# A change to a kernel

A Trainium2 kernel in Tile for eight cores. Each change is traced through the code before it is run; then its result is given, and at the end why.

## The inputs

From the reference program:

~~~python
kernel_name = 'mk_cond_seq_d2_seqx_r4_ef5251'
~~~

The reference program's inputs, by name, type and shape, before any split over the cores:

~~~text
x: bfloat16 [64, 64, 256]
cond_1024: bfloat16 [64, 256]
L0_cond_W_qkv: bfloat16 [256, 768]
L0_cond_b_qkv: bfloat16 [768]
L0_cond_W_proj: bfloat16 [256, 256]
L0_cond_b_proj: bfloat16 [256]
L0_cond_W_fc1: bfloat16 [256, 1024]
L0_cond_b_fc1: bfloat16 [1024]
L0_cond_W_fc2: bfloat16 [1024, 256]
L0_cond_b_fc2: bfloat16 [256]
L0_cond_W_ada: bfloat16 [256, 1536]
L0_cond_b_ada: bfloat16 [1536]
L1_cond_w_proj: bfloat16 [512, 256]
L1_cond_b_proj: bfloat16 [512]
L1_cond_rms_weight: bfloat16 [256]
~~~

## The kernel

This version passes the check below. Lines that stand in the diff are not repeated here, as marked.

~~~python
import concourse.tile as tile
# ... lines 2 to 7 stand in the diff
NT = 4
MAGIC = 12582912.0
def input_shard_spec():
    dp = ("core_a", "core_b", "hbm")
    return {"x": (dp, None, None), "cond_1024": (dp, None)}
def kernel(tc: tile.TileContext, ins: dict, outs: list) -> None:
# ... lines 14 to 219 stand in the diff
                T.transpose(p[:, k, :], z[:, 128 * k : 128 * k + 128], ident[:])
            return p
        def modT(z, sc, t):
            p = transpose256(z)
            h = wp.tile([128, 2, 128], BF, name="hT")
            V.tensor_tensor(
                h[:].rearrange("p k (b n) -> p k b n", b=2),
                p[:].rearrange("p k (b n) -> p k b n", b=2),
                sc[:, :, 2 * t : 2 * t + 2].unsqueeze(3).to_broadcast([128, 2, 2, 64]),
# ... lines 229 to 239 stand in the diff
                    T.matmul(
                        pq[:, m, :], w_qkv[:, k, 128 * m : 128 * m + 128], hT[:, k, :],
                        start=(k == 0), stop=(k == 1),
                    )
            qT = wp.tile([128, 2, 128], BF, name="qT")
# ... lines 245 to 251 stand in the diff
            for v in range(4):
                S.activation(kv[:, v, :, :], pq[:, 2:4, :], ACT.Copy, scale=mask[:, v : v + 1])
            pv = ps([128, 2, 8, 16])
            for b in range(2):
                for par in range(2):
                    for k in range(2):
                        wv = w_qkv[:, k, 512:768].rearrange("p (j a d) -> p j a d", a=2, d=16)[:, :, par, :]
                        T.matmul(
# ... lines 260 to 305 stand in the diff
            V.tensor_tensor(
# ... lines 307 to 370 stand in the diff
~~~

## The check

Each version is built for the chip and then run in the instruction-level simulator with its race detector on. The run must end, and the outputs must be finite and agree with the reference within bounds. A version can fail by a data race, a semaphore race, a deadlock, NaN or inf, wrong values, a read of memory that it has not written, or a refusal by the build. The simulator fills memory that was never written with NaN and refuses most reads of bytes that still belong to an earlier tile. Tile gives a tile its slot at its first write; tiles of one tag take their slots in the order in which the code first writes them, while other ready work may be reordered; a deadlock over slots is found when the kernel is built.

## Change 1, to the kernel above

~~~diff
--- before.py
+++ after.py
@@ -2,6 +2,7 @@
 from concourse import mybir
 BF = mybir.dt.bfloat16
 F32 = mybir.dt.float32
+U32 = mybir.dt.uint32
 ALU = mybir.AluOpType
 ACT = mybir.ActivationFunctionType
 AX = mybir.AxisListType
@@ -14,206 +15,207 @@
     nc = tc.nc
     V, S, T, G = nc.vector, nc.scalar, nc.tensor, nc.gpsimd
     out = outs[0]
-    with tc.sbuf_pool(name="const", bufs=1) as cp, tc.sbuf_pool(name="work", bufs=2) as wp, tc.psum_pool(
-        name="ps", bufs=6
+    with tc.sbuf_pool(name="const", bufs=1) as cp, tc.sbuf_pool(name="work", bufs=3) as wp, tc.psum_pool(
+        name="ps", bufs=4
     ) as pp, tc.psum_pool(name="psl", bufs=1) as pl:
         def ps(shape, dt=F32):
             return pp.tile(shape, dt, name="s")
-        c_sb = cp.tile([8, 256], BF, name="c_sb")
-        nc.sync.dma_start(out=c_sb[:], in_=ins["cond_1024"][:, :])
-        x_sb = cp.tile([128, NT, 256], BF, name="x_sb")
-        xin = ins["x"][:, :, :].rearrange("(t b) n f -> t (b n) f", b=2)
-        for t in range(NT):
-            nc.sync.dma_start(out=x_sb[:, t, :], in_=xin[t])
-        w_ada = cp.tile([128, 2, 1536], BF, name="w_ada")
-        ada_in = ins["L0_cond_W_ada"][:, :].rearrange("(k p) f -> p k f", p=128)
-        nc.sync.dma_start(out=w_ada[:, :, 0:512], in_=ada_in[:, :, 0:512])
-        def load_w(name, cols, kt, eng=nc.sync):
-            w = cp.tile([128, kt, cols], BF, name="w_" + name)
-            eng.dma_start(out=w[:], in_=ins[name][:, :].rearrange("(k p) f -> p k f", p=128))
-            return w
-        w_qkv = load_w("L0_cond_W_qkv", 768, 2)
-        nc.sync.dma_start(out=w_ada[:, :, 512:1536], in_=ada_in[:, :, 512:1536])
-        w_pr = load_w("L0_cond_W_proj", 256, 2)
-        w_f1 = load_w("L0_cond_W_fc1", 1024, 2)
-        w_f2 = load_w("L0_cond_W_fc2", 256, 8)
-        w_l1 = load_w("L1_cond_w_proj", 256, 4)
-        def load_row(name, n):
-            r = cp.tile([1, n], BF, name="r_" + name)
-            G.dma_start(out=r[:], in_=ins[name][:].unsqueeze(0))
-            return r
-        r_ada = load_row("L0_cond_b_ada", 1536)
-        r_qkv = load_row("L0_cond_b_qkv", 768)
-        r_pr = load_row("L0_cond_b_proj", 256)
-        r_f1 = load_row("L0_cond_b_fc1", 1024)
-        r_f2 = load_row("L0_cond_b_fc2", 256)
-        bl1 = cp.tile([8, 512], BF, name="bl1")
-        G.dma_start(out=bl1[:], in_=ins["L1_cond_b_proj"][:].partition_broadcast(8))
-        rms8 = cp.tile([8, 256], BF, name="rms8")
-        G.dma_start(out=rms8[:], in_=ins["L1_cond_rms_weight"][:].partition_broadcast(8))
         ident = cp.tile([128, 128], BF, name="ident")
         V.memset(ident[:], 1.0)
         G.affine_select(
             out=ident[:], in_=ident[:], pattern=[[-1, 128]], base=0, channel_multiplier=1,
             compare_op=ALU.is_equal, fill=0.0,
         )
-        ones = cp.tile([1, 128], BF, name="ones")
+        ones = cp.tile([1, 8], BF, name="ones")
         V.memset(ones[:], 1.0)
+        mhalf = cp.tile([128, 4], F32, name="mhalf")
+        V.memset(mhalf[:], -0.5)
+        ones32 = cp.tile([128, 128], F32, name="ones32")
+        V.memset(ones32[:], 1.0)
+        c_sb = cp.tile([8, 256], BF, name="c_sb")
+        nc.sync.dma_start(out=c_sb[:], in_=ins["cond_1024"][:, :])
+        x_sb = cp.tile([128, NT, 256], BF, name="x_sb")
+        xin = ins["x"][:, :, :].rearrange("(t b) n f -> (b n) t f", b=2)
+        nc.sync.dma_start(out=x_sb[:, 0:2, :], in_=xin[:, 0:2, :])
+        w_ada = cp.tile([128, 2, 1536], BF, name="w_ada")
+        ada_in = ins["L0_cond_W_ada"][:, :].rearrange("(k p) f -> p k f", p=128)
+        nc.sync.dma_start(out=w_ada[:, :, 0:512], in_=ada_in[:, :, 0:512])
+        nc.sync.dma_start(out=x_sb[:, 2:4, :], in_=xin[:, 2:4, :])
+        def load_w(name, cols, kt, eng=nc.sync):
+            w = cp.tile([128, kt, cols], BF, name="w_" + name)
+            eng.dma_start(out=w[:], in_=ins[name][:, :].rearrange("(k p) f -> p k f", p=128))
+            return w
+        def load_row(name, n, eng):
+            r = cp.tile([1, n], BF, name="r_" + name)
+            eng.dma_start(out=r[:], in_=ins[name][:].unsqueeze(0))
+            return r
+        r_ada = load_row("L0_cond_b_ada", 1536, nc.scalar)
+        r_qkv = load_row("L0_cond_b_qkv", 768, nc.scalar)
+        w_qkv = load_w("L0_cond_W_qkv", 768, 2)
+        w_l1 = load_w("L1_cond_w_proj", 256, 4)
+        nc.sync.dma_start(out=w_ada[:, :, 512:1536], in_=ada_in[:, :, 512:1536])
+        w_pr = load_w("L0_cond_W_proj", 256, 2)
+        w_f1 = load_w("L0_cond_W_fc1", 1024, 2)
+        w_f2 = load_w("L0_cond_W_fc2", 256, 8)
         mask = cp.tile([128, 4], F32, name="mask")
         V.tensor_reduce(
             mask[:], ident[:].rearrange("p (r v i) -> p v r i", r=2, v=4), axis=AX.XY, op=ALU.add
         )
-        sel = cp.tile([16, 16, 64], BF, name="sel")
-        G.tensor_copy(sel[:], ident[0:16, 0:16].unsqueeze(2).to_broadcast([16, 16, 64]))
-        sel8 = cp.tile([8, 8, 64], BF, name="sel8")
-        G.tensor_copy(sel8[:], ident[0:8, 0:8].unsqueeze(2).to_broadcast([8, 8, 64]))
-        mhalf = cp.tile([128, 1], F32, name="mhalf")
-        V.memset(mhalf[:], -0.5)
-        ones32 = cp.tile([128, 128], F32, name="ones32")
-        V.memset(ones32[:], 1.0)
-        vbk = []
-        for t in range(NT):
-            vt = cp.tile([128, 2, 8, 2, 17], BF, name=f"vblk{t}")
-            G.memset(vt[:], 0.0)
-            G.memset(vt[0:64, :, :, 0, 16:17], 1.0)
-            G.memset(vt[64:128, :, :, 1, 16:17], 1.0)
-            vbk.append(vt)
-        th = cp.tile([8, 256], F32, name="th")
-        S.activation(th[:], c_sb[:], ACT.Tanh, scale=0.5)
-        sil = cp.tile([8, 256], F32, name="sil")
-        V.scalar_tensor_tensor(sil[:], th[:], 1.0, c_sb[:], op0=ALU.add, op1=ALU.mult)
-        silb = cp.tile([8, 256], BF, name="silb")
-        V.tensor_scalar(silb[:], sil[:], 0.5, None, op0=ALU.mult)
-        p = ps([128, 2, 8], BF)
-        for k in range(2):
-            T.transpose(p[:, k, :], silb[:, 128 * k : 128 * k + 128], ident[0:8, 0:8])
-        silT = cp.tile([128, 2, 8], BF, name="silT")
-        V.tensor_copy(silT[:], p[:])
-        def adaT(ms):
-            p = ps([128, len(ms), 8])
-            for i, m in enumerate(ms):
+        sel = cp.tile([128, 16, 64], BF, name="sel")
+        vbf = cp.tile([128, NT * 544], BF, name="vbk")
+        G.memset(vbf[:].bitcast(U32), 0)
+        vbk = vbf[:].rearrange("p (t b j a d) -> p t b j a d", t=NT, b=2, j=8, a=2, d=17)
+        for par in range(2):
+            G.memset(vbk[64 * par : 64 * par + 64, :, :, :, par, 16:17].rearrange("p t b j o -> p (t b j) o"), 1.0)
+        G.tensor_copy(sel[:], ident[:, 0:16].unsqueeze(2).to_broadcast([128, 16, 64]))
+        sel8 = cp.tile([128, 8, 64], BF, name="sel8")
+        G.tensor_copy(sel8[:], ident[:, 0:8].unsqueeze(2).to_broadcast([128, 8, 64]))
+        pb = cp.tile([128, 256], BF, name="pb")
+        b1 = cp.tile([128, 1024], BF, name="b1")
+        b2 = cp.tile([128, 256], BF, name="b2")
+        G.memset(pb[:].bitcast(U32), 0)
+        G.memset(b1[:].bitcast(U32), 0)
+        G.memset(b2[:].bitcast(U32), 0)
+        nm = [cp.tile([128, 128], BF, name=f"nm{i}") for i in range(2)]
+        for n in nm:
+            G.memset(n[:].bitcast(U32), 0)
+        r_pr = load_row("L0_cond_b_proj", 256, G)
+        r_f1 = load_row("L0_cond_b_fc1", 1024, G)
+        G.dma_start(out=b2[0:8, :], in_=ins["L0_cond_b_fc2"][:].partition_broadcast(8))
+        bl1 = cp.tile([8, 512], BF, name="bl1")
+        G.dma_start(out=bl1[:], in_=ins["L1_cond_b_proj"][:].partition_broadcast(8))
+        rms8 = cp.tile([8, 256], BF, name="rms8")
+        G.dma_start(out=rms8[:], in_=ins["L1_cond_rms_weight"][:].partition_broadcast(8))
+        gate = cp.tile([128, NT, 2, 256], BF, name="gate")
+        ab = cp.tile([128, NT, 2, 256], BF, name="ab")
+        def token_rows(dst, rows):
+            for t in range(NT):
+                for b in range(2):
+                    i = 2 * t + b
+                    nc.sync.dma_start(
+                        out=dst[64 * b : 64 * b + 64, t, :, :].rearrange("p g f -> p (g f)"),
+                        in_=rows[i : i + 1, :, :].rearrange("p g f -> p (g f)").unsqueeze(1).to_broadcast([1, 64, 512]),
+                    )
+        K = {}
+        def setup():
+            th = cp.tile([8, 256], F32, name="th")
+            S.activation(th[:], c_sb[:], ACT.Tanh, scale=0.5)
+            sil = cp.tile([8, 256], F32, name="sil")
+            V.scalar_tensor_tensor(sil[:], th[:], 1.0, c_sb[:], op0=ALU.add, op1=ALU.mult)
+            silb = cp.tile([8, 256], BF, name="silb")
+            V.tensor_scalar(silb[:], sil[:], 0.5, None, op0=ALU.mult)
+            p = ps([128, 2, 8], BF)
+            for k in range(2):
+                T.transpose(p[:, k, :], silb[:, 128 * k : 128 * k + 128], ident[0:8, 0:8])
+            silT = cp.tile([128, 2, 8], BF, name="silT")
+            V.tensor_copy(silT[:], p[:])
+            def adaT(ms):
+                p = ps([128, len(ms), 8])
+                for i, m in enumerate(ms):
+                    f = slice(128 * m, 128 * m + 128)
+                    for k in range(2):
+                        T.matmul(p[:, i, :], w_ada[:, k, f], silT[:, k, :], start=(k == 0), stop=False)
+                    T.matmul(p[:, i, :], r_ada[:, f], ones[:], start=False, stop=True)
+                return p
+            p = adaT([0, 1, 2, 3])
+            s1p = cp.tile([128, 2, 8], F32, name="s1p")
+            V.tensor_scalar(s1p[:], p[:, 2:4, :], 1.0, None, op0=ALU.add)
+            sh1 = cp.tile([128, 2, 8], BF, name="sh1")
+            V.tensor_copy(sh1[:], p[:, 0:2, :])
+            K["s1p"] = s1p
+            p = ps([128, 4, 8])
+            for i, m in enumerate([0, 1, 4, 5]):
                 f = slice(128 * m, 128 * m + 128)
                 for k in range(2):
-                    T.matmul(p[:, i, :], w_ada[:, k, f], silT[:, k, :], start=(k == 0), stop=False)
-                T.matmul(p[:, i, :], r_ada[:, f], ones[:, 0:8], start=False, stop=True)
-            return p
-        p = adaT([0, 1, 2, 3])
-        sh1 = cp.tile([128, 2, 8], BF, name="sh1")
-        V.tensor_copy(sh1[:], p[:, 0:2, :])
-        s1p = cp.tile([128, 2, 8], F32, name="s1p")
-        V.tensor_scalar(s1p[:], p[:, 2:4, :], 1.0, None, op0=ALU.add)
-        p = ps([128, 4, 8])
-        for i, m in enumerate([0, 1, 4, 5]):
-            f = slice(128 * m, 128 * m + 128)
-            for k in range(2):
-                T.matmul(p[:, i, :], w_qkv[:, k, f], sh1[:, k, :], start=(k == 0), stop=False)
-            T.matmul(p[:, i, :], r_qkv[:, f], ones[:, 0:8], start=False, stop=True)
-        qb = cp.tile([128, 2, 8], F32, name="qb")
-        V.tensor_copy(qb[:], p[:, 0:2, :])
-        vb = cp.tile([128, 2, 8], BF, name="vb")
-        V.tensor_copy(vb[:], p[:, 2:4, :])
-        p = ps([8, 256])
-        for k in range(2):
-            T.matmul(p[:], vb[:, k, :], w_pr[:, k, :], start=(k == 0), stop=False)
-        T.matmul(p[:], ones[:, 0:8], r_pr[:], start=False, stop=True)
-        pb = cp.tile([8, 256], BF, name="pb")
-        S.copy(pb[:], p[:])
-        p = adaT([6, 7, 8, 9])
-        sh2 = cp.tile([128, 2, 8], BF, name="sh2")
-        V.tensor_copy(sh2[:], p[:, 0:2, :])
-        s2p = cp.tile([128, 2, 8], F32, name="s2p")
-        V.tensor_scalar(s2p[:], p[:, 2:4, :], 1.0, None, op0=ALU.add)
-        b1 = cp.tile([8, 1024], BF, name="b1")
-        for h in range(2):
-            f = slice(512 * h, 512 * h + 512)
+                    T.matmul(p[:, i, :], w_qkv[:, k, f], sh1[:, k, :], start=(k == 0), stop=False)
+                T.matmul(p[:, i, :], r_qkv[:, f], ones[:], start=False, stop=True)
+            qb = cp.tile([128, 2, 8], F32, name="qb")
+            V.tensor_copy(qb[:], p[:, 0:2, :])
+            vb = cp.tile([128, 2, 8], BF, name="vb")
+            V.tensor_copy(vb[:], p[:, 2:4, :])
+            K["qb"] = qb
+            wabs = cp.tile([128, 1], F32, name="wabs")
+            wjunk = cp.tile([128, 1024], BF, name="wjunk")
+            S.activation(wjunk[:], w_l1[:].rearrange("p m k -> p (m k)"), ACT.Abs, accum_out=wabs[:])
+            yield
+            grow = cp.tile([8, 2, 256], BF, name="grow")
+            p = ps([8, 2, 256])
+            for i, c0 in enumerate([512, 1280]):
+                f = slice(c0, c0 + 256)
+                for k in range(2):
+                    T.matmul(p[:, i, :], silT[:, k, :], w_ada[:, k, f], start=(k == 0), stop=False)
+                T.matmul(p[:, i, :], ones[:], r_ada[:, f], start=False, stop=True)
+            S.copy(grow[:], p[:])
+            token_rows(gate, grow)
+            p = ps([8, 256])
+            for k in range(2):
+                T.matmul(p[:], vb[:, k, :], w_pr[:, k, :], start=(k == 0), stop=False)
+            T.matmul(p[:], ones[:], r_pr[:], start=False, stop=True)
+            V.tensor_copy(pb[0:8, :], p[:])
+            p = ps([128, 1])
+            T.matmul(p[:], ones32[:], wabs[:], start=True, stop=True)
+            wmean = cp.tile([128, 1], F32, name="wmean")
+            V.tensor_scalar(wmean[:], p[:], 1.0 / 131072.0, 1e-5, op0=ALU.mult, op1=ALU.max)
+            wsc = cp.tile([128, 1], F32, name="wsc")
+            V.reciprocal(wsc[:], wmean[:])
+            wr = cp.tile([128, 1024], F32, name="wr")
+            wq = cp.tile([128, 4, 256], BF, name="wq")
+            G.tensor_scalar(wr[:], w_l1[:].rearrange("p m k -> p (m k)"), wsc[:], MAGIC, op0=ALU.mult, op1=ALU.add)
+            yield
+            p = adaT([6, 7, 8, 9])
+            s2p = cp.tile([128, 2, 8], F32, name="s2p")
+            V.tensor_scalar(s2p[:], p[:, 2:4, :], 1.0, None, op0=ALU.add)
+            sh2 = cp.tile([128, 2, 8], BF, name="sh2")
+            V.tensor_copy(sh2[:], p[:, 0:2, :])
+            K["s2p"] = s2p
+            G.tensor_scalar(wr[:], wr[:], MAGIC, 1.0, op0=ALU.subtract, op1=ALU.min)
+            yield
+            for h in range(2):
+                f = slice(512 * h, 512 * h + 512)
+                p = ps([8, 512])
+                for k in range(2):
+                    T.matmul(p[:], sh2[:, k, :], w_f1[:, k, f], start=(k == 0), stop=False)
+                T.matmul(p[:], ones[:], r_f1[:, f], start=False, stop=True)
+                S.copy(b1[0:8, f], p[:])
+            G.tensor_scalar(wq[:].rearrange("p m k -> p (m k)"), wr[:], -1.0, None, op0=ALU.max)
+            yield
+            cmx = cp.tile([8, 1], F32, name="cmx")
+            V.tensor_reduce(cmx[:], c_sb[:], axis=AX.X, op=ALU.max, apply_absolute_value=True)
+            cinv = cp.tile([8, 1], F32, name="cinv")
+            V.tensor_scalar(cinv[:], cmx[:], 1e-5, 1.0 / 127.0, op0=ALU.max, op1=ALU.mult)
+            csc = cp.tile([8, 1], F32, name="csc")
+            V.reciprocal(csc[:], cinv[:])
+            cr = cp.tile([8, 256], F32, name="cr")
+            G.tensor_scalar(cr[:], c_sb[:], csc[:], MAGIC, op0=ALU.mult, op1=ALU.add)
+            G.tensor_scalar(cr[:], cr[:], MAGIC, 127.0, op0=ALU.subtract, op1=ALU.min)
+            cq = cp.tile([8, 256], BF, name="cq")
+            G.tensor_scalar(cq[:], cr[:], -128.0, None, op0=ALU.max)
+            yield
+            wqT = cp.tile([128, 2, 512], BF, name="wqT")
+            for k in range(2):
+                p = ps([128, 512], BF)
+                for m in range(4):
+                    T.transpose(p[:, 128 * m : 128 * m + 128], wq[:, m, 128 * k : 128 * k + 128], ident[:])
+                S.copy(wqT[:, k, :], p[:])
+            yield
+            p = ps([128, 2, 8], BF)
+            for k in range(2):
+                T.transpose(p[:, k, :], cq[:, 128 * k : 128 * k + 128], ident[0:8, 0:8])
+            cqT = cp.tile([128, 2, 8], BF, name="cqT")
+            V.tensor_copy(cqT[:], p[:])
             p = ps([8, 512])
             for k in range(2):
-                T.matmul(p[:], sh2[:, k, :], w_f1[:, k, f], start=(k == 0), stop=False)
-            T.matmul(p[:], ones[:, 0:8], r_f1[:, f], start=False, stop=True)
-            S.copy(b1[:, f], p[:])
-        grow = cp.tile([8, 2, 256], BF, name="grow")
-        p = ps([8, 2, 256])
-        for i, c0 in enumerate([512, 1280]):
-            f = slice(c0, c0 + 256)
-            for k in range(2):
-                T.matmul(p[:, i, :], silT[:, k, :], w_ada[:, k, f], start=(k == 0), stop=False)
-            T.matmul(p[:, i, :], ones[:, 0:8], r_ada[:, f], start=False, stop=True)
-        S.copy(grow[:], p[:])
-        gate = cp.tile([128, NT, 2, 256], BF, name="gate")
-        for t in range(NT):
-            for b in range(2):
-                i = 2 * t + b
-                nc.sync.dma_start(
-                    out=gate[64 * b : 64 * b + 64, t, :, :].rearrange("p g f -> p (g f)"),
-                    in_=grow[i : i + 1, :, :].rearrange("p g f -> p (g f)").unsqueeze(1).to_broadcast([1, 64, 512]),
-                )
-        wabs = cp.tile([128, 1], F32, name="wabs")
-        V.tensor_reduce(
-            wabs[:], w_l1[:].rearrange("p m k -> p (m k)"), axis=AX.X, op=ALU.add, apply_absolute_value=True
-        )
-        p = ps([128, 1])
-        T.matmul(p[:], ones32[:], wabs[:], start=True, stop=True)
-        wmean = cp.tile([128, 1], F32, name="wmean")
-        V.tensor_scalar(wmean[:], p[:], 1.0 / 131072.0, 1e-5, op0=ALU.mult, op1=ALU.max)
-        wsc = cp.tile([128, 1], F32, name="wsc")
-        V.reciprocal(wsc[:], wmean[:])
-        wr = cp.tile([128, 1024], F32, name="wr")
-        w_l1f = w_l1[:].rearrange("p m k -> p (m k)")
-        G.tensor_scalar(wr[:], w_l1f, wsc[:], MAGIC, op0=ALU.mult, op1=ALU.add)
-        wq = cp.tile([128, 4, 256], BF, name="wq")
-        G.tensor_scalar(wr[:], wr[:], MAGIC, 1.0, op0=ALU.subtract, op1=ALU.min)
-        G.tensor_scalar(wq[:].rearrange("p m k -> p (m k)"), wr[:], -1.0, None, op0=ALU.max)
-        wqT = cp.tile([128, 2, 512], BF, name="wqT")
-        for k in range(2):
-            p = ps([128, 512], BF)
-            for m in range(4):
-                T.transpose(p[:, 128 * m : 128 * m + 128], wq[:, m, 128 * k : 128 * k + 128], ident[:])
-            S.copy(wqT[:, k, :], p[:])
-        cmx = cp.tile([8, 1], F32, name="cmx")
-        V.tensor_reduce(cmx[:], c_sb[:], axis=AX.X, op=ALU.max, apply_absolute_value=True)
-        cinv = cp.tile([8, 1], F32, name="cinv")
-        V.tensor_scalar(cinv[:], cmx[:], 1e-5, 1.0 / 127.0, op0=ALU.max, op1=ALU.mult)
-        csc = cp.tile([8, 1], F32, name="csc")
-        V.reciprocal(csc[:], cinv[:])
-        cr = cp.tile([8, 256], F32, name="cr")
-        V.tensor_scalar(cr[:], c_sb[:], csc[:], MAGIC, op0=ALU.mult, op1=ALU.add)
-        V.tensor_scalar(cr[:], cr[:], MAGIC, 127.0, op0=ALU.subtract, op1=ALU.min)
-        cq = cp.tile([8, 256], BF, name="cq")
-        V.tensor_scalar(cq[:], cr[:], -128.0, None, op0=ALU.max)
-        p = ps([128, 2, 8], BF)
-        for k in range(2):
-            T.transpose(p[:, k, :], cq[:, 128 * k : 128 * k + 128], ident[0:8, 0:8])
-        cqT = cp.tile([128, 2, 8], BF, name="cqT")
-        V.tensor_copy(cqT[:], p[:])
-        p = ps([8, 512])
-        for k in range(2):
-            T.matmul(p[:], cqT[:, k, :], wqT[:, k, :], start=(k == 0), stop=(k == 1))
-        fac = cp.tile([8, 1], F32, name="fac")
-        V.tensor_tensor(fac[:], cinv[:], wmean[0:8, :], op=ALU.mult)
-        emb = cp.tile([8, 512], F32, name="emb")
-        V.scalar_tensor_tensor(emb[:], p[:], fac[:], bl1[:], op0=ALU.mult, op1=ALU.add)
-        arow = cp.tile([8, 2, 256], BF, name="arow")
-        V.scalar_tensor_tensor(arow[:, 0, :], emb[:, 0:256], 1.0, rms8[:], op0=ALU.add, op1=ALU.mult)
-        V.tensor_copy(arow[:, 1, :], emb[:, 256:512])
-        ab = cp.tile([128, NT, 2, 256], BF, name="ab")
-        for t in range(NT):
-            for b in range(2):
-                i = 2 * t + b
-                nc.sync.dma_start(
-                    out=ab[64 * b : 64 * b + 64, t, :, :].rearrange("p g f -> p (g f)"),
-                    in_=arow[i : i + 1, :, :].rearrange("p g f -> p (g f)").unsqueeze(1).to_broadcast([1, 64, 512]),
-                )
-        def layernorm(src):
-            st = wp.tile([128, 6], F32, name="st")
-            V.bn_stats(st[:], src)
-            mv = wp.tile([128, 2], F32, name="mv")
-            V.bn_aggr(mv[:], st[:])
-            rs = wp.tile([128, 1], F32, name="rs")
-            G.tensor_scalar(mv[:, 1:2], mv[:, 1:2], 1e-6, None, op0=ALU.add)
-            G.tensor_tensor(rs[:], mv[:, 1:2], mhalf[:], op=ALU.pow)
-            z = wp.tile([128, 256], BF, name="z")
-            V.tensor_scalar(z[:], src, mv[:, 0:1], rs[:], op0=ALU.subtract, op1=ALU.mult)
-            return z
+                T.matmul(p[:], cqT[:, k, :], wqT[:, k, :], start=(k == 0), stop=(k == 1))
+            fac = cp.tile([8, 1], F32, name="fac")
+            V.tensor_tensor(fac[:], cinv[:], wmean[0:8, :], op=ALU.mult)
+            emb = cp.tile([8, 512], F32, name="emb")
+            V.scalar_tensor_tensor(emb[:], p[:], fac[:], bl1[:], op0=ALU.mult, op1=ALU.add)
+            arow = cp.tile([8, 2, 256], BF, name="arow")
+            G.tensor_scalar(emb[:, 0:256], emb[:, 0:256], 1.0, None, op0=ALU.add)
+            G.tensor_tensor(arow[:, 0, :], emb[:, 0:256], rms8[:], op=ALU.mult)
+            G.tensor_copy(arow[:, 1, :], emb[:, 256:512])
+            token_rows(ab, arow)
+            yield
         def transpose256(z):
             p = ps([128, 2, 128], BF)
             for k in range(2):
@@ -229,11 +231,26 @@
                 op=ALU.mult,
             )
             return h
-        x2s = []
-        last_exp = None
-        for t in range(NT):
-            z = layernorm(x_sb[:, t, :])
-            hT = modT(z, s1p, t)
+        mv1 = cp.tile([128, NT, 2], F32, name="mv1")
+        rs1 = cp.tile([128, NT], F32, name="rs1")
+        every = [cp.tile([128, 8, 256], BF, name=f"every{t}") for t in range(NT)]
+        of = out[:, :, :].rearrange("(r t b) n f -> t (b n) r f", r=8, b=2)
+        def ln1_stats(ts):
+            for t in ts:
+                st = wp.tile([128, 6], F32, name="st")
+                V.bn_stats(st[:], x_sb[:, t, :])
+                V.bn_aggr(mv1[:, t, :], st[:])
+            a, b = ts[0], ts[-1] + 1
+            ve = wp.tile([128, NT], F32, name="ve1")
+            V.tensor_scalar(ve[:, a:b], mv1[:, a:b, 1], 1e-6, None, op0=ALU.add)
+            G.tensor_tensor(rs1[:, a:b], ve[:, a:b], mhalf[:, a:b], op=ALU.pow)
+        last_exp = [None]
+        def run_tile(t, cc):
+            z = wp.tile([128, 256], BF, name="z")
+            zeng = V if t == 0 else G
+            zeng.tensor_scalar(z[:], x_sb[:, t, :], mv1[:, t, 0:1], rs1[:, t : t + 1], op0=ALU.subtract, op1=ALU.mult)
+            hT = modT(z, K["s1p"], t)
+            yield
             pq = ps([128, 4, 128])
             for m in range(4):
                 for k in range(2):
@@ -245,7 +262,7 @@
             V.tensor_tensor(
                 qT[:].rearrange("p m (b n) -> p m b n", b=2),
                 pq[:, 0:2, :].rearrange("p m (b n) -> p m b n", b=2),
-                qb[:, :, 2 * t : 2 * t + 2].unsqueeze(3).to_broadcast([128, 2, 2, 64]),
+                K["qb"][:, :, 2 * t : 2 * t + 2].unsqueeze(3).to_broadcast([128, 2, 2, 64]),
                 op=ALU.add,
             )
             kv = wp.tile([128, 4, 2, 128], BF, name="kv")
@@ -260,46 +277,57 @@
                             pv[64 * par : 64 * par + 64, b, :, :], hT[:, k, 64 * b : 64 * b + 64], wv,
                             start=(k == 0), stop=(k == 1),
                         )
-            vt = vbk[t]
-            for par in range(2):
-                pr = slice(64 * par, 64 * par + 64)
-                S.copy(vt[pr, :, :, par, 0:16], pv[pr, :, :, :])
-            L = pl.tile([128, 2, 512], F32, name="L")
+            yield
+            A = pl.tile([128, 2, 512], F32, name="A")
             for mt in range(2):
                 for r in range(2):
                     for b in range(2):
                         rr = slice(64 * r, 64 * r + 64)
                         tb = slice(64 * b, 64 * b + 64)
                         T.matmul(
-                            L[tb, r, 256 * mt : 256 * mt + 256], qT[rr, mt, tb], kv[rr, :, mt, tb],
-                            start=(mt == 0), stop=False, skip_group_check=True,
+                            A[tb, r, 256 * mt : 256 * mt + 256], qT[rr, mt, tb], kv[rr, :, mt, tb],
+                            start=(mt == 0), stop=(mt == 1), skip_group_check=True,
                         )
-            nm = wp.tile([128, 16], BF, name="nm")
+            B = pl.tile([128, 2, 4, 128], F32, name="B")
+            for mt in range(2):
+                for vp in range(2):
+                    for b in range(2):
+                        for r in range(2):
+                            rr = slice(64 * r, 64 * r + 64)
+                            tb = slice(64 * b, 64 * b + 64)
+                            T.matmul(
+                                B[:, r, 2 * mt + vp, tb], kv[rr, 2 * vp : 2 * vp + 2, mt, tb], qT[rr, mt, tb],
+                                start=(mt + vp + b == 0), stop=False, skip_group_check=True,
+                            )
+            n = nm[t % 2]
             with nc.allow_low_precision("the row maximum rounded to bf16"):
                 V.tensor_reduce(
-                    nm[:], L[:].rearrange("p r (h m) -> p (r h) m", m=64), axis=AX.X, op=ALU.max, negate=True
+                    n[:, 0:16], A[:].rearrange("p r (h m) -> p (r h) m", m=64), axis=AX.X, op=ALU.max, negate=True
                 )
-            pn = ps([16, 128], BF)
-            T.transpose(pn[:], nm[:], ident[:])
-            nmT = wp.tile([16, 128], BF, name="nmT")
+            for par in range(2):
+                pr = slice(64 * par, 64 * par + 64)
+                S.copy(vbk[pr, t, :, :, par, 0:16], pv[pr, :, :, :])
+            yield
+            pn = ps([128, 128], BF)
+            T.transpose(pn[:], n[:], ident[:])
+            nmT = wp.tile([128, 128], BF, name="nmT")
             V.tensor_copy(nmT[:], pn[:])
             for r in range(2):
-                T.matmul(
-                    L[:, r, :], nmT[:], sel[:, 8 * r : 8 * r + 8, :], start=False, stop=True, skip_group_check=True
-                )
-            E = wp.tile([128, 2, 512], BF, name="E")
-            last_exp = S.activation(E[:], L[:], ACT.Exp, scale=0.25)
-            pe = ps([128, 8, 128], BF)
+                for c in range(4):
+                    hh = 8 * r + 2 * c
+                    T.matmul(
+                        B[:, r, c, :], sel[:, hh : hh + 2, :], nmT[:], start=False, stop=(c == 3), skip_group_check=True
+                    )
+            E = wp.tile([128, 8, 128], BF, name="E")
+            last_exp[0] = S.activation(E[:].rearrange("p c n -> p (c n)"), B[:].rearrange("p r c n -> p (r c n)"), ACT.Exp, scale=0.25)
+            yield
+            po = ps([128, 8, 2, 17])
             for j in range(8):
                 mt, r, vp = j // 4, (j // 2) % 2, j % 2
-                T.transpose(pe[:, j, :], E[:, r, 256 * mt + 128 * vp : 256 * mt + 128 * vp + 128], ident[:])
-            eT = wp.tile([128, 8, 128], BF, name="eT")
-            V.tensor_copy(eT[:], pe[:])
-            po = ps([128, 8, 2, 17])
-            for j in range(8):
+                c = 4 * r + 2 * mt + vp
                 for b in range(2):
                     tb = slice(64 * b, 64 * b + 64)
-                    T.matmul(po[tb, j, :, :], eT[:, j, tb], vt[:, b, j, :, :], start=True, stop=True)
+                    T.matmul(po[tb, j, :, :], E[:, c, tb], vbk[:, t, b, j, :, :], start=True, stop=True)
             rec = wp.tile([128, 8, 2], F32, name="rec")
             V.reciprocal(rec[:], po[:, :, :, 16])
             o = wp.tile([128, 256], BF, name="o")
@@ -307,64 +335,89 @@
                 o[:].rearrange("p (j a d) -> p j a d", a=2, d=16), po[:, :, :, 0:16],
                 rec[:].unsqueeze(3).to_broadcast([128, 8, 2, 16]), op=ALU.mult,
             )
+            yield
             p = transpose256(o)
             oT = wp.tile([128, 2, 128], BF, name="oT")
-            V.tensor_copy(oT[:], p[:])
+            S.copy(oT[:], p[:])
+            tok = sel8[:, 2 * t : 2 * t + 2, :]
             p = ps([128, 256])
-            for k in range(2):
-                T.matmul(p[:], oT[:, k, :], w_pr[:, k, :], start=(k == 0), stop=False)
-            T.matmul(p[:], sel8[:, 2 * t : 2 * t + 2, :], pb[:], start=False, stop=True)
-            x2 = cp.tile([128, 256], BF, name=f"x2_{t}")
+            T.matmul(p[:], tok, pb[:], start=True, stop=False)
+            for k in range(2):
+                T.matmul(p[:], oT[:, k, :], w_pr[:, k, :], start=False, stop=(k == 1))
+            x2 = wp.tile([128, 256], BF, name="x2", bufs=4)
             gp = wp.tile([128, 256], BF, name="gp")
             V.tensor_tensor(gp[:], p[:], gate[:, t, 0, :], op=ALU.mult)
-            V.tensor_tensor(x2[:], gp[:], x_sb[:, t, :], op=ALU.add)
-            x2s.append(x2)
-        mine = [cp.tile([128, 256], BF, name=f"mine{t}") for t in range(NT)]
-        for t in range(NT):
-            x2 = x2s[t]
-            z = layernorm(x2[:])
-            hT = modT(z, s2p, t)
+            G.tensor_tensor(x2[:], gp[:], x_sb[:, t, :], op=ALU.add)
+            yield
+            st = wp.tile([128, 6], F32, name="st")
+            V.bn_stats(st[:], x2[:])
+            mv = wp.tile([128, 2], F32, name="mv")
+            V.bn_aggr(mv[:], st[:])
+            ve = wp.tile([128, 2], F32, name="ve")
+            V.tensor_scalar(ve[:, 0:1], mv[:, 1:2], 1e-6, None, op0=ALU.add)
+            G.tensor_tensor(ve[:, 1:2], ve[:, 0:1], mhalf[:, 0:1], op=ALU.pow)
+            z = wp.tile([128, 256], BF, name="z2")
+            V.tensor_scalar(z[:], x2[:], mv[:, 0:1], ve[:, 1:2], op0=ALU.subtract, op1=ALU.mult)
+            hT = modT(z, K["s2p"], t)
+            yield
             g = wp.tile([128, 8, 128], BF, name="g")
+            p = pl.tile([128, 8, 128], F32, name="A" if t % 2 == 0 else "B")
+            for m in range(8):
+                f = slice(128 * m, 128 * m + 128)
+                T.matmul(p[:, m, :], b1[:, f], tok, start=True, stop=False)
+                for k in range(2):
+                    T.matmul(p[:, m, :], w_f1[:, k, f], hT[:, k, :], start=False, stop=(k == 1))
             for h in range(2):
-                p = ps([128, 4, 128])
-                for i in range(4):
-                    m = 4 * h + i
-                    f = slice(128 * m, 128 * m + 128)
-                    for k in range(2):
-                        T.matmul(p[:, i, :], w_f1[:, k, f], hT[:, k, :], start=(k == 0), stop=False)
-                    T.matmul(p[:, i, :], b1[:, f], sel8[:, 2 * t : 2 * t + 2, :], start=False, stop=True)
-                ge = S.activation(g[:, 4 * h : 4 * h + 4, :], p[:], ACT.Gelu_apprx_tanh)
+                hs = slice(4 * h, 4 * h + 4)
+                ge = S.activation(g[:, hs, :], p[:, hs, :], ACT.Gelu_apprx_tanh)
                 tc.add_manual_dep(
-                    ge.ins, last_exp.ins.name,
+                    ge.ins, last_exp[0].ins.name,
                     mybir.DependencyInfo(mybir.DependencyClass.NoSync, mybir.DependencyReason.DATA),
                     reason="one table switch",
                 )
+            yield
             p = ps([128, 256])
+            T.matmul(p[:], tok, b2[:], start=True, stop=False)
             for m in range(8):
-                T.matmul(p[:], g[:, m, :], w_f2[:, m, :], start=(m == 0), stop=False)
-            T.matmul(p[:], ones[:], r_f2[:], start=False, stop=True)
+                T.matmul(p[:], g[:, m, :], w_f2[:, m, :], start=False, stop=(m == 7))
             gp = wp.tile([128, 256], BF, name="gp2")
             V.tensor_tensor(gp[:], p[:], gate[:, t, 1, :], op=ALU.mult)
             x3 = wp.tile([128, 256], BF, name="x3")
             V.tensor_tensor(x3[:], gp[:], x2[:], op=ALU.add)
             sq = wp.tile([128, 256], BF, name="sq")
-            ms = wp.tile([128, 1], F32, name="ms")
-            S.activation(sq[:], x3[:], ACT.Square, scale=1.0 / 16.0, accum_out=ms[:])
-            rr = wp.tile([128, 1], F32, name="rr")
-            G.tensor_scalar(ms[:], ms[:], 1e-6, None, op0=ALU.add)
-            G.tensor_tensor(rr[:], ms[:], mhalf[:], op=ALU.pow)
+            ms = wp.tile([128, 3], F32, name="ms")
+            S.activation(sq[:], x3[:], ACT.Square, scale=1.0 / 16.0, accum_out=ms[:, 0:1])
+            V.tensor_scalar(ms[:, 1:2], ms[:, 0:1], 1e-6, None, op0=ALU.add)
+            G.tensor_tensor(ms[:, 2:3], ms[:, 1:2], mhalf[:, 0:1], op=ALU.pow)
             u = wp.tile([128, 256], BF, name="u")
-            V.scalar_tensor_tensor(u[:], x3[:], rr[:], ab[:, t, 0, :], op0=ALU.mult, op1=ALU.mult)
-            V.tensor_tensor(mine[t][:], u[:], ab[:, t, 1, :], op=ALU.add)
-        every = [cp.tile([128, 8, 256], BF, name=f"every{t}") for t in range(NT)]
-        of = out[:, :, :].rearrange("(r t b) n f -> t (b n) r f", r=8, b=2)
+            V.scalar_tensor_tensor(u[:], x3[:], ms[:, 2:3], ab[:, t, 0, :], op0=ALU.mult, op1=ALU.mult)
+            mine = wp.tile([128, 256], BF, name="mine", bufs=4)
+            V.tensor_tensor(mine[:], u[:], ab[:, t, 1, :], op=ALU.add)
+            inc = cc.remote_dma_broadcast_einops(
+                every[t][:], mine[:], remote_sem=cc.sems[t], repeat="R p f -> S p R f"
+            )
+            cc.wait_inc(cc.sems[t], inc, acquire=[every[t][:]])
+            nc.sync.dma_start(out=of[t], in_=every[t][:])
+            yield
         with tc.collective(
             replica_groups=[list(range(8))], shared_outs=[e[:] for e in every], sems=NT
         ) as cc:
+            st = setup()
+            ln1_stats([0, 1])
+            next(st)
+            ln1_stats([2, 3])
+            gens = [run_tile(t, cc) for t in range(NT)]
+            NS = 9
+            at = {}
             for t in range(NT):
-                inc = cc.remote_dma_broadcast_einops(
-                    every[t][:], mine[t][:], remote_sem=cc.sems[t], repeat="R p f -> S p R f"
-                )
-                cc.wait_inc(cc.sems[t], inc, acquire=[every[t][:]])
-        for t in range(NT):
-            nc.sync.dma_start(out=of[t], in_=every[t][:])
+                prev = -1
+                for s in range(NS):
+                    k = max(prev + 1, 2 * t + s)
+                    if s >= 7:
+                        k = max(k, 10 + t + (s - 7))
+                    at.setdefault(k, []).append(t)
+                    prev = k
+            for k in sorted(at):
+                for t in at[k]:
+                    next(gens[t], None)
+                next(st, None)
~~~

### Trace

1. Hunks in order.
- H1: adds `U32`.
- H2: `wp` bufs 2→3, `pp` bufs 6→4. Constants, loads and setup are reordered. `sel`, `sel8`, `pb`, `b1`, `b2`, `nm` become 128 partitions, zero-filled through uint32 views. `vbk` becomes one tile. Setup becomes a generator with seven yields. `wabs` moves to ScalarE, `cr`/`cq` and `arow` to GpSimd.
- H3: `ln1_stats`, and `run_tile` as a generator.
- H4: `qb` is read from `K`.
- H5: two PSUM tiles, `A` and `B`, replace `L`. Scores are also built transposed in `B`, so the E transposes go.
- H6: bias matmuls come first, the MLP uses `A`/`B` PSUM, the broadcasts and out DMAs move into the tile body, and the interleaving loop stands inside the collective.

2. PSUM space. `s` is at most [128,4,128] F32 = 2048 B, so 4 banks. `A` is 2·512·4 = 4096 B, 2 banks; `B` is 2·4·128·4 = 4096 B, 2 banks. The MLP tile [128,8,128] F32 is 4096 B under the same tags. The sum is 4+2+2 = 8, the whole of PSUM. `po` takes 272·4 = 1088 B, inside one bank.

3. SBUF. `every` 16 KiB, weights about 20 KiB, `gate`+`ab` 8 KiB, other constants about 35 KiB, and the work pool about 12 KiB × 3 plus the extra bufs. The total is near 120 KiB, well under 208.

4. The schedule. For t=0, stages 0..6 fall at k=0..6, then 7 at 10 and 8 at 11. t=1: 2..8, 11, 12. t=2: 4..10, 12, 13. t=3: 6..12, 13, 14. `run_tile` has nine yields, matching `NS = 9`, so the last stage runs. Setup segment 1 runs before the loop; segments 2..7 run after the tiles of k=0..5.

5. Are names and data present before their reads? `K["s1p"]` and `K["qb"]` come from segment 1. `pb` and `gate` come from segment 2 (k=0) and are read in stage 5 at k=5. `K["s2p"]` is set at k=1, read at k=6. `b1` is written at k=2, read at k=10. `ab` is filled at k=5, read at k=11. Every write precedes its read in code order.

6. Slots, a possible cycle? `hT` (3 slots) is first written: t0,t1,t2 stage 0 at k=0,2,4; t0 stage 6, then t3 stage 0, at k=6; t1 at k=8; t2 at k=10; t3 at k=12. Before t1's second, t0's second and t3's first are live, and t2's first was read at k=5. Before t2's second, t3's first was read at k=7; t0's stage 7 also precedes it within k=10. For t3's second, all earlier reads lie before it. `g` is written at 10,11,12,13 and each is read one k later, ahead of the next tile's stage. `x2` and `mine` have `bufs=4`, one per tile.

7. PSUM tags. `A` is written for attention at k=2,4,6,8, then MLP t0 at 10 and t2 at 12. `B` is the same for attention, finishing with the Exp of t3 at k=9, then MLP t1 at 11 and t3 at 13. Each attention holder is drained by its reduce or Exp before the next request in code. Among `s` tiles only `pv` crosses a yield; its readers `S.copy(vbk[pr, t, :, :, par, 0:16], ...)` need neither a later `s` tile nor `A`/`B`. Four slots suffice.

8. The manual dependence. Could a Gelu precede and wait on a later Exp that needs its bank? At t0 stage 7, k=10, `last_exp[0]` already is t3's Exp of k=9. That Exp depends on no Gelu, so no loop forms.

9. Accumulation bits of `A`. For each r and b, mt=0 starts and clears bank r over the 64 partitions of tb; mt=1 goes to columns 256..511 without start and finds clear bits, hence overwrites. Row tile r writes only bank r, so the two row tiles never share a bank.

10. Bits of `B`. `start=(mt + vp + b == 0)` holds once per r, on all 128 partitions, as bank r's first matmul. The other seven per bank hit fresh columns and overwrite. The `sel` matmuls then add on set bits; c==3 stops. This is the Trainium skill's PSUM idiom of one `first_mm` per bank with disjoint columns.

11. Is the transposed algebra right? `kv[rr, 2*vp:2*vp+2, mt, tb]` has 2·64 columns, so `B` partition = 64·a+m and free = query. Head pair j = 4mt+2r+vp; E column c = 4r+2mt+vp, the flattening of (r, 2mt+vp). `A`'s maximum column is 8r+4mt+v; `hh = 8*r+2*c` with local c=2mt+vp gives 8r+4mt+2vp, and `sel[:, hh:hh+2, :]` sends row hh+a to partitions 64a+m. `vbk` rows 64·par+m with a=par match this, for the same b on both sides. Last case mt=r=vp=1: j=7, c=7, hh=14, heads 14 and 15: consistent.

12. Zero rows, a NaN source? `n[:, 0:16]` is rewritten and columns 16..127 stay zero; `nmT` is therefore finite and `sel` rows 16+ are zero. `sel8` rows 8+ are zero, and `pb`, `b1`, `b2` rows 8+ are zeroed. All uint32 views have even lengths (2176/2 = 1088). The ones column: strides 34, 272, 544 merge as `(t b j)`, and 0:16 is filled per parity.

13. Bias order. `tok` with `pb` or `b2` starts, later matmuls add, the last stops. `b2[0:8]` holds the same row eight times, so each token selects it once. The MLP opens and closes one m before the next starts, so clearing the bank's bits harms no open group.

14. Operand legality. GpSimd touches SBUF only, `w_l1`, `c_sb`, `emb`, `x_sb`, `gp`, `ve` among others. `pb`'s PSUM source is copied by VectorE. ScalarE `Abs` gives its sum to F32 `wabs`; `wjunk` is scratch. `mv1[:, a:b, 1]` and `ve[:, a:b]` are both [128,2].

15. The collective. Each `cc.sems[t]` still has one broadcast and one `wait_inc`; `acquire=[every[t][:]]` stands before the out DMA. Could the early DMA read before peers write? The acquire covers exactly the buffer read. `mine` has one slot per tile and is never overwritten. No broadcast depends on an earlier tile's arrival, so waiting cores cannot block one another in the dataflow.

16. Weighing. No step left a fault. The riskiest access is `B` with one start per bank and its reuse by the MLP; the expression `start=(mt + vp + b == 0)` and the k=9 before k=11 order close it. A smaller doubt is the out DMA inside the collective, closed by the acquire. The forecast is a pass.

Verdict before the run: it passes the check (chance of passing: 82 in 100).

### Result

The version was refused by the build.

~~~text
AssertionError: matmul: the stationary operand (lhsT) lowers to [[1024, 64], [256, 2], [1, 64]], which must be a [K, M] pattern with exactly one free dimension (got 3 dims including the partition dim); slice or rearrange lhsT so its free dims merge (the compiler back end: "RHS AP can only have one free dimension")
~~~

## Why change 1 failed

Another version passed the same check. Against the failing version (the hunks that bear on the fault; 2 others are left out):

~~~diff
--- before.py
+++ after.py
@@ -265,9 +265,12 @@
                 K["qb"][:, :, 2 * t : 2 * t + 2].unsqueeze(3).to_broadcast([128, 2, 2, 64]),
                 op=ALU.add,
             )
-            kv = wp.tile([128, 4, 2, 128], BF, name="kv")
+            kv = wp.tile([128, 2, 2, 4, 64], BF, name="kv")
             for v in range(4):
-                S.activation(kv[:, v, :, :], pq[:, 2:4, :], ACT.Copy, scale=mask[:, v : v + 1])
+                S.activation(
+                    kv[:, :, :, v, :].rearrange("p m b n -> p (m b) n"),
+                    pq[:, 2:4, :].rearrange("p m (b n) -> p (m b) n", n=64), ACT.Copy, scale=mask[:, v : v + 1],
+                )
             pv = ps([128, 2, 8, 16])
             for b in range(2):
                 for par in range(2):
@@ -285,7 +288,7 @@
                         rr = slice(64 * r, 64 * r + 64)
                         tb = slice(64 * b, 64 * b + 64)
                         T.matmul(
-                            A[tb, r, 256 * mt : 256 * mt + 256], qT[rr, mt, tb], kv[rr, :, mt, tb],
+                            A[tb, r, 256 * mt : 256 * mt + 256], qT[rr, mt, tb], kv[rr, mt, b, :, :].rearrange("p v n -> p (v n)"),
                             start=(mt == 0), stop=(mt == 1), skip_group_check=True,
                         )
             B = pl.tile([128, 2, 4, 128], F32, name="B")
@@ -296,7 +299,7 @@
                             rr = slice(64 * r, 64 * r + 64)
                             tb = slice(64 * b, 64 * b + 64)
                             T.matmul(
-                                B[:, r, 2 * mt + vp, tb], kv[rr, 2 * vp : 2 * vp + 2, mt, tb], qT[rr, mt, tb],
+                                B[:, r, 2 * mt + vp, tb], kv[rr, mt, b, 2 * vp : 2 * vp + 2, :].rearrange("p v n -> p (v n)"), qT[rr, mt, tb],
                                 start=(mt + vp + b == 0), stop=False, skip_group_check=True,
                             )
             n = nm[t % 2]
~~~

The rule comes from the message: a matmul's stationary operand must be [K, M] with exactly one free dimension. The change adds matmuls into `B` whose second argument is `kv[rr, 2 * vp : 2 * vp + 2, mt, tb]`.

`kv` is `[128, 4, 2, 128]`, so a partition row is 1024 elements, `v` steps 256, `mt` steps 128 and the token steps 1. The slice takes 64 partitions, two `v` values and 64 tokens: [[1024, 64], [256, 2], [1, 64]], the very pattern in the message. The two free dimensions would merge only if `v` stepped 64.

The older kernel also sliced `kv` by `v`, `mt` and `tb`. There `kv[rr, :, mt, tb]` was the third argument, the moving operand, and `qT[rr, mt, tb]`, a single run, was stationary.

The repair stores `kv` as `[128, 2, 2, 4, 64]`. Now `v` steps 64 over runs of 64, so `kv[rr, mt, b, 2 * vp : 2 * vp + 2, :]` merges into one run of 128 columns in the same (v, n) order. The rewritten `S.activation` fills that layout and the `A` matmul is re-indexed to it. The new layout is the cure; the `.rearrange("p v n -> p (v n)")` only names the merged dimension.

On a chip. The build refuses this version, so no program exists and nothing reaches a chip.

The trace in hindsight. Step 11 quoted the faulty operand and went past it: "`kv[rr, 2*vp:2*vp+2, mt, tb]` has 2·64 columns". It counted the columns and took 128 of them as a legal stationary operand without working out their strides. From `kv = wp.tile([128, 4, 2, 128], BF, name="kv")` the step of `v` is 2·128 = 256, while one token run covers 64, so two free dimensions remain.

Step 14, headed operand legality, covered GpSimd, ScalarE and VectorE operands but no TensorE operand, although the diff, which keeps `kv` as the moving operand for `A`, also makes it the stationary operand for `B`.

A contrast was printed: `sel8[:, 2 * t : 2 * t + 2, :]` was already a stationary operand in the older kernel that passed, and its step of 64 over runs of 64 merges. Harmless slips stand elsewhere. Step 1 says that `sel` and `sel8` are zero-filled through uint32 views, but they are copied from `ident`, whose zeros they take; `nm` already had 128 partitions. Step 3 puts the other constants at about 35 KiB; the printed shapes sum to about 41 KiB, so the total is near 125 KiB, still well under 208. Step 6 calls t3's first `hT` live before t1's second at k=8, although it was read at k=7, as the step itself says later. Step 16's forecast falls with step 11.

To carry over. When a change moves a sliced tile from a matmul's moving to its stationary operand, compute each free step from the tile's shape: outside the DoubleRow modes, the build accepts the stationary slice only if its free dimensions merge into one.
